# A change to a kernel

A Trainium2 kernel in raw Bass. Each change is traced through the code before it is run; then its result is given, and at the end why.

## The inputs

From the reference program:

~~~python
kernel_name = 'mk_gps_d1_gnn_r8_eb5b8d'
~~~

The reference program's inputs, by name, type and shape:

~~~text
x: float32 [6250, 256]
src: int32 [106250]
dst: int32 [106250]
L0_gnn_weight: float32 [256, 256]
L0_gnn_attn_l: float32 [4, 64]
L0_gnn_attn_r: float32 [4, 64]
L0_mix_Wqkv: float32 [256, 768]
L0_mix_Wproj: float32 [256, 256]
L0_mix_bproj: float32 [256]
L0_mix_ln_g: float32 [256]
L0_mix_ln_b: float32 [256]
L0_mix_Wg1: float32 [256, 64]
L0_mix_bg1: float32 [64]
L0_mix_Wg2: float32 [64, 256]
L0_mix_bg2: float32 [256]
L0_ffn_Wr: float32 [256, 8]
L0_ffn_br: float32 [8]
L0_ffn_ln_g: float32 [8, 256]
L0_ffn_ln_b: float32 [8, 256]
L0_ffn_W1: float32 [8, 256, 1024]
L0_ffn_b1: float32 [8, 1024]
L0_ffn_W2: float32 [8, 1024, 256]
L0_ffn_b2: float32 [8, 256]
~~~

## The kernel

This version passes the check below. Parts that the changes do not touch are left out, as marked.

~~~python
import concourse.bass as bass
from concourse import mybir
from contextlib import ExitStack
from collections import namedtuple
P = 128
N, C = 6250, 256
NT = 50
NP = NT * P
LAST = N // P
NK = C // P
HG, DG = 4, 64
DM = 32
GH = C // 4
NE, HID = 8, 1024
HJ = HID // 2
HC = HJ // P
FT = (2 * N + NE * (P - 1)) // P
ROW = C + 2 * HG
WM = C + ROW + GH
EPS = 1e-5
BIG = 3.0e38
Tile = namedtuple("Tile", "t u i")
def back(tile, lag):
    t, u = tile.t - lag, (tile.u - lag) % 2
    if isinstance(t, int) and not 0 <= t < NT:
        return None
    return Tile(t, u, tile.i + (tile.u - lag - u) // 2)
def sweep(eng, last_lag, step):
    lead = 2 * ((last_lag + 1) // 2)
    for s in range(lead):
        step(Tile(s, s % 2, s // 2))
    with eng.Fori(lead // 2, NT // 2) as i:
        for u in range(2):
            step(Tile(2 * i + u, u, i))
    for s in range(NT, NT + last_lag):
        step(Tile(s, s % 2, s // 2))
def done(tile):
    return tile.t + 3
def freed(tile):
    return tile.t + 1
def landed(tile, each=16):
    return tile.i * each + 2 * each
def left(tile, each=16):
    return tile.i * each + each
def gps_layer(nc, x, edges, wk, wqT, wv, wgnn, attn, wproj, bproj, vecs, wg1, bg1, wg2,
              wr, br, flng, flnb, w1, b1, w2, b2, out, xt_table, al_table, x4_table, xb_table):
    fp32, fp32r, i32 = mybir.dt.float32, mybir.dt.float32r, mybir.dt.int32
    ALU = mybir.AluOpType
    ACT = mybir.ActivationFunctionType
    AX = mybir.AxisListType
    ds = bass.ds
    with ExitStack() as ctx:
        def sb(name, shape, dt=fp32):
            return ctx.enter_context(nc.sbuf_tensor(name, shape, dt))
        with nc.sbuf_tensor("R1", [P, 2 * NK * NP], fp32) as R1:
            kT_all, v_all = R1[:, 0:NK * NP], R1[:, NK * NP:2 * NK * NP]
        w1_all = sb("w1_all", [P, NE * NK * HID])[:, :]
        w1_high, w1_low = sb("w1_high", [P, 2, NK * HID], fp32r), sb("w1_low", [P, 2, NK * HID], fp32r)
        xsT_high, xsT_low = sb("xsT_high", [P, 2, C], fp32r), sb("xsT_low", [P, 2, C], fp32r)
        R2 = sb("R2", [P, NE * NK * HID])
        xnT_all, hg_all = R2[:, 0:NK * NP], R2[:, NK * NP:NK * NP + NT * GH]
        w2_all = R2
        RA = sb("RA", [P, NK * WM + NK * C + 2 * C])
        wm = RA[:, 0:NK * WM].rearrange("p (k c) -> p k c", k=NK)
        wk_sb = RA[:, NK * WM:NK * (WM + C)].rearrange("p (k c) -> p k c", k=NK)
        attn_sb = RA[:, NK * (WM + C):NK * (WM + C) + 2 * C].rearrange("p (s c) -> p s c", s=2)
        b2_all = RA[:, 0:NE * C]
        R3 = sb("R3", [P, 5120])
        def pair(at, width):
            return R3[:, at:at + 2 * width].rearrange("p (u c) -> p u c", u=2)
        x_sb, xn, xnT, xt_sb = pair(0, C), pair(512, C), pair(1024, C), pair(1536, ROW)
        sg, og, x2, x4 = pair(2064, C), pair(2576, C), pair(3088, C), pair(3600, C)
        tmp, hgT, hgb, hgpre = pair(4112, DG), pair(4240, P), pair(4496, GH), pair(4624, GH)
        ek, ekT = sg, og
        ttb = R3[:, 1024:1024 + NE * P]
        rv, ohb, far = (R3[:, a:a + 4 * w].rearrange("p (b c) -> p b c", b=4) for a, w in ((0, 2 * FT), (1050, P), (1562, FT)))
        xs, xsT = R3[:, 0:C], R3[:, C:2 * C]
        hidT = R3[:, 512:512 + 2 * HID].rearrange("p (u c) -> p u c", u=2)
        y1, yw = R3[:, 3584:3584 + C], R3[:, 3840:3840 + C]
        wqT_sb = sb("wqT_sb", [P, NK, C])
        R4 = sb("R4", [P, 2 * NK * C])
        wproj_sb, m1 = (R4[:, j * NK * C:(j + 1) * NK * C].rearrange("p (k c) -> p k c", k=NK) for j in range(2))
        wg2_sb = sb("wg2_sb", [GH, C])
        bproj_sb, bg1_sb, br_sb = sb("bproj_sb", [P, C]), sb("bg1_sb", [P, GH]), sb("br_sb", [P, NE])
        vec = sb("vec", [P, 3, NK])
        wr_sb = sb("wr_sb", [P, NK, NE])
        flng_sb, flnb_sb = sb("flng_sb", [P, NK * NE]), sb("flnb_sb", [P, NK * NE])
        b1_sb = sb("b1_sb", [P, NE * 2 * HC])
        ident, ones, upper = sb("ident", [P, P]), sb("ones", [P, P]), sb("upper", [P, P])
        cols = sb("cols", [P, P])
        ctx_bd = sb("ctx_bd", [P, NK, P])
        edges_i = sb("edges_i", [P, NT * 2], i32)
        idx = sb("idx", [P, 4], i32)
        st, mv = sb("st", [P, 2, 6]), sb("mv", [P, 2, 2])
        va, rs, r2 = (sb(n, [P, 2, w]) for n, w in (("va", 3), ("rs", 3), ("r2", 1)))
# ... lines 96 to 99 left out
        TE = NT * NE
        logits = wqT_sb[:, :, :].rearrange("p k c -> p (k c)")[:, 0:TE]
        work, chosen, oh0, oh1 = (R3[:, 2048 + j * TE:2048 + (j + 1) * TE] for j in range(4))
        oh = [oh0, oh1]
        pos = R3[:, 2048 + 4 * TE:2048 + 5 * TE + NE]
        tok = R4[:, 0:16 * NT].rearrange("p (j t) -> p j t", t=NT)
        tok_i = R3[:, 4352:4352 + 6 * NT].bitcast(i32).rearrange("p (j t) -> p j t", t=NT)
        gidx, sidx, slot_w, te = (R3[:, 4652 + j * FT:4652 + (j + 1) * FT] for j in range(4))
# ... lines 108 to 110 left out
        small = sb("small", [P, 4, NE])
        small_i = sb("small_i", [P, 2, NE], i32)
        dummy = sb("dummy_row", [P, 1])
        zrow = sb("zrow", [P, C])
        bank = [ctx.enter_context(nc.psum_tensor(f"bank{b}", [P, 512], fp32)) for b in range(8)]
        at_start = {}
        def counts(prefix, names, start):
            made = [ctx.enter_context(nc.semaphore(f"{prefix}_{n}")) for n in names.split()]
            for s in made:
                at_start[id(s)] = (s, start)
            return made
        a_stats, a_mv, a_va, a_pow, a_r2, a_xn, a_tr, a_xnT, a_all, a_xb = counts(
            "a", "stats mv va pow r2 xn tr xnT all xb", 2)
        a_kmm, a_vmm, a_gmm, a_kc, a_vc, a_row, a_hg, a_gelu = counts(
            "a", "kmm vmm gmm kc vc row hg gelu", 2)
        k_exp, k_tr, k_cp, k_mm = counts("k", "exp tr cp mm", 2)
        b_omm, b_htr, b_hgT, b_gmm, b_sg, b_og, b_pmm = counts("b", "omm htr hgT gmm sg og pmm", 2)
        b_hgb, b_idx, b_al, b_lk, b_alpha, b_exp = counts("b", "hgb idx al lk alpha exp", 2)
        b_g0, b_g1, b_g2, b_gn, b_mix, b_x2, b_stats, b_mv = counts("b", "g0 g1 g2 gn mix x2 stats mv", 2)
        b_va, b_rstd, b_r2, b_x3, b_x4, b_tr, b_xnT, b_lmm, b_lc = counts(
            "b", "va rstd r2 x3 x4 tr xnT lmm lc", 2)
        t_oh, t_idx, t_mm = counts("t", "oh idx mm", 4)
        t_far, t_w = counts("t", "far0 far1 far2", 1), counts("t", "w0 w1 w2 w3", 1)
        f_gi, f_si, f_x, f_xe, f_xh, f_xl, f_h, f_ge, f_y, f_y1, f_yw = counts(
            "f", "gi si x xe xh xl hmm gelu ymm y1 yw", 1)
        f_wh, f_wl = counts("f", "wh0 wh1", 1), counts("f", "wl0 wl1", 1)
        a_in, a_xbo, b_in = counts("a", "in0 in1", 16), counts("a", "xbo0 xbo1", 16), counts("b", "in0 in1", 16)
        a_tab = counts("a", "tab0 tab1", 32)
        b_x2o, b_x4o = counts("b", "x2o0 x2o1", 16), counts("b", "x4o0 x4o1", 16)
        b_gat, (f_gat, f_add) = counts("b", "gat0 gat1", 0), counts("f", "gat add", 0)
        (s_w, s_pool, s_half, s_lnb, s_bg, s_bgc, s_prep, s_kmax, s_csum, s_ctx, s_m1, s_m1c, s_w1, s_w2, s_b2,
         s_r, s_chosen, s_tot, s_ttb, s_pos, s_diff, s_exp, s_low, s_table, s_slots, s_dummy) = counts(
            "s", "w pool half lnb bg bgc prep kmax csum ctx m1 m1c w1 w2 b2 r chosen tot ttb pos diff exp low table slots dummy", 0)
        s_held = counts("s", "held_dve held_pe held_pool", 0)
        block = ctx.enter_context(nc.Block())
        x_t, out_t, xt_t, al_t, x4_t, xb_t = (a.rearrange("(t p) c -> t p c", p=P)
                                        for a in (x, out, xt_table, al_table, x4_table, xb_table))
        def tile_of(all_tokens, k, tile):
            return all_tokens[:, ds(tile.t * P + k * NP, P)]
        @block.sync
        def _(sp):
            for t, a in ((wm[:, :, 0:C], wv), (wm[:, :, C:2 * C], wgnn), (wm[:, :, C + ROW:WM], wg1),
                         (wk_sb, wk), (attn_sb, attn), (wqT_sb, wqT), (wproj_sb, wproj), (wg2_sb, wg2),
                         (bproj_sb, bproj), (bg1_sb, bg1), (br_sb, br), (vec, vecs), (wr_sb, wr),
                         (flng_sb, flng), (flnb_sb, flnb), (b1_sb, b1), (edges_i, edges)):
                sp.dma_start(t if isinstance(t, bass.AP) else t[:], a).then_inc(s_w, 16)
            def load_a(s):
                sp.lower_val(s.t), sp.lower_val(freed(s)), sp.lower_val(landed(s))
                if e := back(s, 0):
                    sp.wait_ge(a_xn, freed(e))
                    sp.wait_ge(a_xb, freed(e))
                    sp.dma_start(x_sb[:, e.u, :], x_t[e.t, :, :]).then_inc(a_in[e.u], 16)
                if e := back(s, 1):
                    sp.lower_val(done(e)), sp.lower_val(e.t)
                    sp.wait_ge(a_xb, done(e))
                    sp.dma_start(xb_t[e.t, :, :], x2[:, e.u, :]).then_inc(a_xbo[e.u], 16)
            sweep(sp, 1, load_a)
            def rows_b(s):
                sp.lower_val(s.t), sp.lower_val(freed(s)), sp.lower_val(s.i)
                if e := back(s, 0):
                    sp.wait_ge(b_x2, freed(e))
                    sp.dma_start(x_sb[:, e.u, :], xb_t[e.t, :, :]).then_inc(b_in[e.u], 16)
                if e := back(s, 2):
                    sp.lower_val(done(e)), sp.lower_val(e.t)
                    sp.wait_ge(b_x2, done(e))
                    sp.dma_start(out_t[e.t, :, :], x2[:, e.u, :]).then_inc(b_x2o[e.u], 16)
                if e := back(s, 5):
                    sp.lower_val(done(e)), sp.lower_val(e.t)
                    sp.wait_ge(b_x4, done(e))
                    sp.dma_start(x4_t[e.t, :, :], x4[:, e.u, :]).then_inc(b_x4o[e.u], 16)
            sp.wait_ge(a_xn, NT + 2)
            for u in range(2):
                sp.wait_ge(a_xbo[u], 16 * (NT // 2 + 1))
            sweep(sp, 5, rows_b)
            sp.wait_ge(s_ctx, 1)
            sp.dma_start(w1_all, w1).then_inc(s_w1, 16)
            sp.dma_start(b2_all, b2).then_inc(s_b2, 16)
            sp.wait_ge(b_omm, NT + 2)
            sp.wait_ge(b_hgb, NT + 2)
            sp.dma_start(w2_all[:, :], w2).then_inc(s_w2, 16)
            sp.dma_start(out[NP:NP + P, :], zrow[:, :]).then_inc(s_dummy, 16)
            sp.wait_ge(s_dummy, 16)
            sp.wait_ge(f_add, 16 * FT)
            for u in range(2):
                sp.wait_ge(b_x2o[u], 16 * (NT // 2 + 1))
                sp.wait_ge(b_x4o[u], 16 * (NT // 2 + 1))
        @block.gpsimd
        def _(pool):
# ... lines 199 to 218 left out
            def power(s, va_sem, s_out, freed_by):
                pool.wait_ge(va_sem, done(s))
                pool.wait_ge(freed_by, freed(s))
                nc.gpsimd.tensor_tensor(rs[:, s.u, :], va[:, s.u, :], cexp[:, :], ALU.pow).then_inc(s_out, 1)
            def step_a(s):
                if back(s, 0):
                    pool.wait_ge(a_r2, freed(s))
                    power(s, a_va, a_pow, a_xn)
                if e := back(s, 1):
                    pool.wait_ge(a_pow, done(e))
                    pool.wait_ge(a_hg, freed(e))
                    nc.gpsimd.tensor_tensor(r2[:, e.u, :], rs[:, e.u, 1:2], rs[:, e.u, 2:3], ALU.mult).then_inc(a_r2, 1)
                if back(s, 0):
                    pool.wait_ge(a_in[s.u], landed(s))
                    pool.wait_ge(a_xbo[s.u], left(s))
                    nc.gpsimd.tensor_tensor(x2[:, s.u, :], x_sb[:, s.u, :], bproj_sb[:, :], ALU.add).then_inc(a_xb, 1)
# ... lines 235 to 239 left out
            def step_b(s):
                if e := back(s, 4):
                    power(e, b_va, b_rstd, b_r2)
                if back(s, 0):
# ... lines 244 to 247 left out
                    pool.sem_inc(s_held[2], 1)
                    nc.gpsimd.indirect_dma_start(out=xt_sb[:, u, :], out_offset=None, in_=xt_table,
                                                 in_offset=bass.IndirectOffsetOnAxis(ap=idx[:, 2 * u:2 * u + 1], axis=0)
                                                 ).then_inc(b_gat[u], 16)
                    nc.gpsimd.indirect_dma_start(out=g2[:, u, :], out_offset=None, in_=al_table,
                                                 in_offset=bass.IndirectOffsetOnAxis(ap=idx[:, 2 * u + 1:2 * u + 2], axis=0)
                                                 ).then_inc(b_gat[u], 16)
            sweep(pool, 4, step_b)
            pool.wait_ge(b_omm, NT + 2)
            pool.wait_ge(b_pmm, NT + 2)
            nc.gpsimd.iota(tok[:, 0, :], pattern=[[P, NT]], base=0, channel_multiplier=1,
                           allow_small_or_imprecise_dtypes=True).then_inc(s_pool, 1)
            pool.wait_ge(s_slots, 1)
            for u in range(2):
                pool.wait_ge(b_x2o[u], 16 * (NT // 2 + 1))
                pool.wait_ge(b_x4o[u], 16 * (NT // 2 + 1))
            pool.wait_ge(s_dummy, 16)
            def gather(t):
                pool.wait_ge(f_x, t + 1)
                nc.gpsimd.tensor_copy(idx[:, 0:1], gidx[:, ds(t, 1)]).then_inc(f_gi, 1)
                pool.wait_ge(f_gi, t + 2)
                pool.sem_inc(s_held[2], 1)
                nc.gpsimd.indirect_dma_start(out=xs, out_offset=None, in_=x4_table,
                                             in_offset=bass.IndirectOffsetOnAxis(ap=idx[:, 0:1], axis=0)
                                             ).then_inc(f_gat, 16)
            def add(t):
                if not (isinstance(t, int) and t == 0):
                    pool.wait_ge(f_add, 16 * t)
                nc.gpsimd.tensor_copy(idx[:, 1:2], sidx[:, ds(t, 1)]).then_inc(f_si, 1)
                pool.wait_ge(f_si, t + 2)
                pool.wait_ge(f_yw, t + 2)
                pool.sem_inc(s_held[2], 1)
                nc.gpsimd.indirect_dma_start(out=out, out_offset=bass.IndirectOffsetOnAxis(ap=idx[:, 1:2], axis=0),
                                             in_=yw, in_offset=None, compute_op=ALU.add).then_inc(f_add, 16)
            for t in range(3):
                gather(t)
            add(0)
            with pool.Fori(3, FT) as t:
                gather(t)
                add(t - 2)
            add(FT - 2)
            add(FT - 1)
        @block.scalar
        def _(act):
            def step_a(s):
                if back(s, 0):
                    act.wait_ge(a_tr, done(s))
                    act.wait_ge(a_gmm, freed(s))
                    nc.scalar.copy(xnT[:, s.u, :], bank[s.u][:, 0:C]).then_inc(a_xnT, 1)
                if e := back(s, 1):
                    u = e.u
                    act.wait_ge(a_kmm, done(e))
                    nc.scalar.copy(kT_all.rearrange("p (k n) -> p k n", k=NK)[:, :, ds(e.t * P, P)],
                                   bank[2 + u][:, 0:C].rearrange("p (k n) -> p k n", k=NK)).then_inc(a_kc, 1)
                    act.wait_ge(a_vmm, done(e))
                    nc.scalar.copy(v_all[:, ds(e.t * C, C)], bank[4 + u][:, 0:C]).then_inc(a_vc, 1)
                if e := back(s, 0):
                    nc.scalar.copy(xnT_all.rearrange("p (k n) -> p k n", k=NK)[:, :, ds(e.t * P, P)],
                                   bank[e.u][:, 0:C].rearrange("p (k n) -> p k n", k=NK)).then_inc(a_all, 1)
                if e := back(s, 3):
                    u = e.u
                    act.wait_ge(a_row, done(e))
                    act.dma_start(xt_t[e.t, :, :], xt_sb[:, u, :]).then_inc(a_tab[u], 16)
                    act.dma_start(al_t[e.t, :, :], xt_sb[:, u, C:C + HG]).then_inc(a_tab[u], 16)
                    act.wait_ge(a_hg, done(e))
                    nc.scalar.activation(hg_all[:, ds(e.t * GH, GH)], hgpre[:, u, :], ACT.Gelu).then_inc(a_gelu, 1)
            sweep(act, 3, step_a)
            act.wait_ge(s_kmax, 3)
            def step_k(s):
                act.wait_ge(k_tr, freed(s))
                for f in range(NK):
                    last = nc.scalar.activation(ek[:, s.u, f * P:(f + 1) * P], tile_of(kT_all, f, s), ACT.Exp,
                                                bias=nkmax[:, f:f + 1], accum_out=ksum[:, ds(s.t + f * NT, 1)])
                last.then_inc(k_exp, 1)
            sweep(act, 0, step_k)
            act.wait_ge(s_m1, 1)
            nc.scalar.copy(m1[:, :, :].rearrange("p k c -> p (k c)"), bank[4][:, 0:NK * C]).then_inc(s_m1c, 1)
            act.wait_ge(a_gelu, NT + 2)
            act.wait_ge(s_half, 2)
            def step_b(s):
                if e := back(s, 8):
                    act.wait_ge(b_lmm, done(e))
                    nc.scalar.copy(logits[:, ds(e.t * NE, NE)], bank[6 + e.u][:, C:C + NE]).then_inc(b_lc, 1)
                if e := back(s, 2):
                    act.wait_ge(b_alpha, done(e))
# ... lines 333 to 335 left out
                if e := back(s, 0):
                    act.wait_ge(b_htr, freed(e))
                    nc.scalar.copy(hgb[:, e.u, :], hg_all[:, ds(e.t * GH, GH)]).then_inc(b_hgb, 1)
                if e := back(s, 2):
                    act.wait_ge(b_exp, done(e))
                    act.wait_ge(b_x2, freed(e))
                    nc.scalar.activation(tmp[:, e.u, :], xt_sb[:, e.u, 0:DG], ACT.Copy, scale=sm[:, e.u, 0:1]).then_inc(b_g0, 1)
                if e := back(s, 2):
                    act.wait_ge(b_gmm, done(e))
                    act.wait_ge(b_og, freed(e))
                    for f in range(NK):
                        last = nc.scalar.activation(sg[:, e.u, f * P:(f + 1) * P], bank[2 + e.u][:, P * (f + 1):P * (f + 2)],
                                                    ACT.Tanh, bias=vec[:, 2, f:f + 1], scale=0.5)
                    last.then_inc(b_sg, 1)
                if e := back(s, 1):
                    act.wait_ge(b_htr, done(e))
                    act.wait_ge(b_gmm, freed(e))
                    nc.scalar.copy(hgT[0:GH, e.u, :], bank[2 + e.u][0:GH, 0:P]).then_inc(b_hgT, 1)
                if e := back(s, 6):
                    act.wait_ge(b_x3, done(e))
# ... lines 356 to 359 left out
                    act.wait_ge(b_lmm, freed(e))
                    nc.scalar.copy(xnT[:, e.u, :], bank[6 + e.u][:, 0:C]).then_inc(b_xnT, 1)
            sweep(act, 8, step_b)
            act.wait_ge(s_diff, 1)
            nc.scalar.activation(tok[:, 4, :], tok[:, 3, :], ACT.Exp).then_inc(s_exp, 1)
            act.wait_ge(s_low, 1)
            def distance(i, b):
                act.wait_ge(t_mm, 4 * i + b + 1)
                nc.scalar.activation(far[:, b, :], cols[:, 0:FT], ACT.Abs, scale=-1.0,
                                     bias=tok[:, 12 + 2 * (b % 2), ds(2 * i + b // 2, 1)]).then_inc(t_far[b], 1)
            def weight(i, b):
                act.wait_ge(t_far[b], i + 2)
                nc.scalar.activation(rv[:, b, FT:2 * FT], far[:, b, :], ACT.Relu, scale=tok[:, 9 + b % 2, ds(2 * i + b // 2, 1)],
                                     bias=tok[:, 5 + b % 2, ds(2 * i + b // 2, 1)]).then_inc(t_w[b], 1)
            with act.Fori(0, NT // 2) as i:
                distance(i, 0)
                distance(i, 1)
                weight(i, 0)
                distance(i, 2)
                weight(i, 1)
                weight(i, 2)
            act.wait_ge(s_slots, 1)
            def rows(t, u, e):
                act.wait_ge(f_x, t + 2)
                act.wait_ge(f_xl, t + 1)
                for k in range(NK):
                    last = nc.scalar.activation(xsT[:, k * P:(k + 1) * P], bank[0][:, k * P:(k + 1) * P], ACT.Identity,
                                                scale=flng_sb[:, ds(e + k * NE, 1)], bias=flnb_sb[:, ds(e + k * NE, 1)])
                last.then_inc(f_xe, 1)
                act.wait_ge(f_xe, t + 2)
                if not (isinstance(t, int) and t < 2):
                    act.wait_ge(f_h, t)
                nc.scalar.copy(xsT_high[:, u, :], xsT).then_inc(f_xh, 1)
                for k in range(NK):
                    nc.scalar.copy(w1_high[:, u, k * HID:(k + 1) * HID], w1_all[:, ds(e * (NK * HID) + k * HID, HID)]
                                   ).then_inc(f_wh[k], 1)
            def gelu(t, u, e):
                act.wait_ge(f_h, t + 2)
                if not (isinstance(t, int) and t < 2):
                    act.wait_ge(f_y, t)
                for c in range(2 * HC):
                    last = nc.scalar.activation(hidT[:, u, c * P:(c + 1) * P], bank[4 + 2 * u + c // HC][:, ds(c % HC * P, P)],
                                                ACT.Gelu, bias=b1_sb[:, ds(e * (2 * HC) + c, 1)])
                last.then_inc(f_ge, 1)
            def expert(t):
                return act.value_load(te[0:1, ds(t, 1)], min_val=0, max_val=NE - 1)
            def step_f(t, u, last=False):
                if not last:
                    rows(t + 1, 1 - u, expert(t + 1))
                gelu(t, u, expert(t))
            act.wait_ge(s_w1, 16)
            rows(0, 0, expert(0))
            step_f(0, 0)
            step_f(1, 1)
            with act.Fori(1, FT // 2) as i:
                step_f(2 * i, 0)
                step_f(2 * i + 1, 1)
            step_f(FT - 1, 0, last=True)
        @block.vector
        def _(dve):
            chained = [0]
            def link(ins):
                chained[0] += 1
                ins.then_inc(s_r, 1)
                dve.wait_ge(s_r, chained[0])
            dve.wait_ge(s_w, 17 * 16)
            dve.wait_ge(s_pool, 12)
            nc.vector.tensor_scalar(vec[:, 2, :], vec[:, 2, :], 0.5, None, ALU.mult).then_inc(s_half, 1)
            nc.vector.tensor_scalar(wproj_sb[:, :, :], wproj_sb[:, :, :], 0.5, None, ALU.mult).then_inc(s_half, 1)
            for k in range(NK):
                for s in range(2):
                    link(nc.vector.tensor_tensor(sg[:, 0, :], wm[:, k, C:2 * C], attn_sb[:, s, :], ALU.mult))
                    link(nc.vector.tensor_reduce(wm[:, k, 2 * C + s * HG:2 * C + (s + 1) * HG],
                                                 sg[:, 0, :].rearrange("p (h d) -> p h d", h=HG), AX.X, ALU.add))
            for k in range(NK):
                nc.vector.tensor_copy(R3[:, 512 + k * P:512 + (k + 1) * P],
                                      vec[:, 1, k:k + 1].to_broadcast([P, P])).then_inc(s_lnb, 1)
            dve.wait_ge(s_bg, 1)
            nc.vector.tensor_tensor(bg1_sb[:, :], bg1_sb[:, :], bank[0][:, 0:GH], ALU.add).then_inc(s_prep, 1)
            for k in range(NK):
                nc.vector.tensor_scalar(wm[:, k, C + ROW:WM], wm[:, k, C + ROW:WM], vec[:, 0, k:k + 1], None,
                                        ALU.mult).then_inc(s_prep, 1)
            dve.wait_ge(s_prep, 1 + NK)
            def variances(s, mv_sem, s_out):
                u = s.u
                dve.wait_ge(mv_sem, done(s))
                nc.vector.tensor_scalar(va[:, u, 0:2], mv[:, u, 1:2].to_broadcast([P, 2]), EPS, None, ALU.add)
                nc.vector.tensor_scalar(va[:, u, 2:3], mv[:, u, 1:2], 1.0 + EPS, EPS * EPS, ALU.mult, ALU.add
                                        ).then_inc(s_out, 1)
            def stats_a(s):
                u = s.u
                dve.wait_ge(a_in[u], landed(s))
                nc.vector.bn_stats(st[:, u, :], x_sb[:, u, :]).then_inc(a_stats, 1)
                dve.wait_ge(a_stats, done(s))
                dve.wait_ge(a_pow, freed(s))
                dve.sem_inc(s_held[0], 1)
                nc.vector.bn_aggr(mv[:, u, :], st[:, u, :]).then_inc(a_mv, 1)
                variances(s, a_mv, a_va)
            def norm_a(s):
                u = s.u
                dve.wait_ge(a_pow, done(s))
                dve.wait_ge(a_tr, freed(s))
                nc.vector.tensor_scalar(xn[:, u, :], x_sb[:, u, :], mv[:, u, 0:1], rs[:, u, 0:1],
                                        ALU.subtract, ALU.mult).then_inc(a_xn, 1)
            def take_a(s):
                u = s.u
                dve.wait_ge(a_kc, done(s))
                nc.vector.tensor_reduce(kmax[:, :, ds(s.t, 1)],
                                        kT_all.rearrange("p (k n) -> p k n", k=NK)[:, :, ds(s.t * P, P)], AX.X, ALU.max)
                dve.wait_ge(a_gmm, done(s))
                dve.wait_ge(a_tab[u], left(s, 32))
                nc.vector.tensor_copy(xt_sb[:, u, :], bank[6 + u][:, 0:ROW]).then_inc(a_row, 1)
                dve.wait_ge(a_gelu, freed(s))
                dve.wait_ge(a_r2, done(s))
                nc.vector.scalar_tensor_tensor(out=hgpre[:, u, :], in0=bank[6 + u][:, ROW:ROW + GH], scalar=r2[:, u, :],
                                               in1=bg1_sb[:, :], op0=ALU.mult, op1=ALU.add).then_inc(a_hg, 1)
            def step_a(s):
                if e := back(s, 1):
                    norm_a(e)
                if back(s, 0):
                    stats_a(s)
                if e := back(s, 3):
                    take_a(e)
# ... lines 483 to 487 left out
            nc.vector.tensor_reduce(nkmax[:, :], kmax[:, :, 0:LAST + 1], AX.X, ALU.max, negate=True).then_inc(s_kmax, 1)
            nc.vector.memset(kv[:, :, N:NP], -1e30).then_inc(s_kmax, 1)
            def step_k(s):
                dve.wait_ge(k_tr, done(s))
                dve.wait_ge(k_mm, freed(s))
                nc.vector.tensor_copy(ekT[:, s.u, :], bank[s.u][:, 0:C]).then_inc(k_cp, 1)
# ... lines 494 to 503 left out
            def mix_b(e):
                dve.wait_ge(b_pmm, done(e))
                dve.wait_ge(b_in[e.u], landed(e))
                nc.vector.tensor_tensor(x_sb[:, e.u, :], bank[4 + e.u][:, 0:C], x_sb[:, e.u, :], ALU.add).then_inc(b_mix, 1)
            def x2_b(e):
                dve.wait_ge(b_mix, done(e))
                dve.wait_ge(b_x2o[e.u], left(e))
                dve.wait_ge(b_gn, done(e))
                nc.vector.scalar_tensor_tensor(out=x2[:, e.u, :].rearrange("p (h d) -> p h d", h=HG),
                                               in0=tmp[:, e.u, :].unsqueeze(1).to_broadcast([P, HG, DG]),
                                               scalar=lg[:, e.u, 10:11],
                                               in1=x_sb[:, e.u, :].rearrange("p (h d) -> p h d", h=HG),
                                               op0=ALU.mult, op1=ALU.add).then_inc(b_x2, 1)
            def stats_b(e):
                dve.wait_ge(b_x2, done(e))
                nc.vector.bn_stats(st[:, e.u, :], x2[:, e.u, :]).then_inc(b_stats, 1)
            def aggr_b(e):
                dve.wait_ge(b_stats, done(e))
                dve.wait_ge(b_rstd, freed(e))
                dve.sem_inc(s_held[0], 1)
                nc.vector.bn_aggr(mv[:, e.u, :], st[:, e.u, :]).then_inc(b_mv, 1)
            def alpha_b(e):
                dve.wait_ge(b_gat[e.u], e.i * 32 + 32)
                dve.wait_ge(b_exp, freed(e))
                nc.vector.tensor_tensor(lg[:, e.u, 0:HG], g2[:, e.u, :], xt_sb[:, e.u, C + HG:ROW], ALU.add).then_inc(b_al, 1)
            def leaky_b(e):
                dve.wait_ge(b_al, done(e))
                nc.vector.scalar_tensor_tensor(out=lg[:, e.u, HG:2 * HG], in0=lg[:, e.u, 0:HG], scalar=0.01,
                                               in1=lg[:, e.u, 0:HG], op0=ALU.mult, op1=ALU.max).then_inc(b_lk, 1)
            def most_b(e):
                dve.wait_ge(b_lk, done(e))
                nc.vector.tensor_reduce(lg[:, e.u, 8:9], lg[:, e.u, HG:2 * HG], AX.X, ALU.max, negate=True
                                        ).then_inc(b_alpha, 1)
            def gate_b(e):
                dve.wait_ge(b_omm, done(e))
                dve.wait_ge(b_sg, done(e))
                dve.wait_ge(b_pmm, freed(e))
                nc.vector.scalar_tensor_tensor(out=og[:, e.u, :], in0=sg[:, e.u, :], scalar=1.0, in1=bank[e.u][:, 0:C],
                                               op0=ALU.add, op1=ALU.mult).then_inc(b_og, 1)
            def head_b(e, h, before, after):
                dve.wait_ge(before, done(e))
                if h == 1:
                    nc.vector.reciprocal(lg[:, e.u, 10:11], lg[:, e.u, 9:10])
                nc.vector.scalar_tensor_tensor(out=tmp[:, e.u, :], in0=xt_sb[:, e.u, h * DG:(h + 1) * DG],
                                               scalar=sm[:, e.u, h:h + 1], in1=tmp[:, e.u, :],
                                               op0=ALU.mult, op1=ALU.add).then_inc(after, 1)
            def norm_b(e):
                u = e.u
                dve.wait_ge(b_rstd, done(e))
                dve.wait_ge(b_tr, freed(e))
                dve.wait_ge(b_x4, freed(e))
                nc.vector.tensor_scalar(xn[:, u, :], x2[:, u, :], mv[:, u, 0:1], rs[:, u, 0:1],
                                        ALU.subtract, ALU.mult).then_inc(b_x3, 1)
                nc.vector.tensor_tensor(r2[:, u, :], rs[:, u, 1:2], rs[:, u, 2:3], ALU.mult).then_inc(b_r2, 1)
            def step_b(s):
                e1, e2, e3, e5 = (back(s, lag) for lag in (1, 2, 3, 5))
# ... lines 560 to 592 left out
            TOK, M, D, DIFF, EXP, W, SLOT = 0, 1, 2, 3, 4, 5, 7
# ... lines 594 to 607 left out
            link(nc.vector.tensor_tensor(te3(chosen), te3(chosen), wide(tok[:, M, :]), ALU.mult))
            nc.vector.tensor_tensor(tok[:, DIFF, :], tok[:, 10, :], tok[:, 9, :], ALU.subtract).then_inc(s_diff, 1)
            dve.sem_inc(s_chosen, 1)
            dve.wait_ge(s_exp, 1)
# ... lines 612 to 639 left out
            for k in range(2):
# ... lines 641 to 649 left out
                link(nc.vector.tensor_copy(tok[:, 12 + 2 * k, :], hi))
            link(nc.vector.tensor_scalar(tok[:, DIFF, :], tok[:, TOK, :], 1.0, None, ALU.add))
            dve.sem_inc(s_low, 1)
            def onehots(s, b, k, t):
                dve.wait_ge(t_mm, s + 1)
                nc.vector.tensor_scalar(ohb[:, b, :], cols[:, :], tok[:, 11 + 2 * k, ds(t, 1)], None,
                                        ALU.is_equal).then_inc(t_oh, 1)
                nc.vector.tensor_scalar(rv[:, b, 0:FT], cols[:, 0:FT], tok[:, 12 + 2 * k, ds(t, 1)],
                                        tok[:, DIFF, ds(t, 1)], ALU.is_equal, ALU.mult).then_inc(t_idx, 1)
                if b == 3:
                    nc.vector.tensor_scalar(rv[:, b, FT:2 * FT], cols[:, 0:FT], tok[:, 12 + 2 * k, ds(t, 1)],
                                            tok[:, W + k, ds(t, 1)], ALU.is_equal, ALU.mult).then_inc(t_w[b], 1)
            with dve.Fori(0, NT // 2) as i:
                for b in range(4):
                    onehots(4 * i + b, b, b % 2, 2 * i + b // 2)
            dve.wait_ge(s_table, 1)
            link(nc.vector.tensor_scalar(sl[:, 0, :], bank[2][:, 0:FT], 1.0, None, ALU.subtract))
            link(nc.vector.tensor_copy(slot_w, bank[2][:, FT:2 * FT]))
            link(nc.vector.tensor_scalar(gidx, sl[:, 0, :], 0.0, None, ALU.max))
            link(nc.vector.tensor_scalar(sl[:, 1, :], sl[:, 0, :], 0.0, None, ALU.is_lt))
            nc.vector.scalar_tensor_tensor(out=sidx, in0=sl[:, 1, :], scalar=dummy[:, 0:1], in1=sl[:, 0, :],
                                           op0=ALU.mult, op1=ALU.add).then_inc(s_slots, 1)
            dve.wait_ge(s_w1, 16)
            dve.wait_ge(s_b2, 16)
            def rest(t, u):
                dve.wait_ge(f_xh, t + 2)
                nc.vector.tensor_tensor(xsT_low[:, u, :], xsT, xsT_high[:, u, :], ALU.subtract).then_inc(f_xl, 1)
                e = expert(t)
                for k in range(NK):
                    dve.wait_ge(f_wh[k], t + 2)
                    nc.vector.tensor_tensor(w1_low[:, u, k * HID:(k + 1) * HID], w1_all[:, ds(e * (NK * HID) + k * HID, HID)],
                                            w1_high[:, u, k * HID:(k + 1) * HID], ALU.subtract).then_inc(f_wl[k], 1)
            def result(t, u):
                dve.wait_ge(f_y, t + 2)
                dve.wait_ge(f_yw, t + 1)
                nc.vector.tensor_tensor(y1, bank[1 + u][:, 0:C], b2_all[:, ds(expert(t) * C, C)], ALU.add).then_inc(f_y1, 1)
                dve.wait_ge(f_y1, t + 2)
                if not (isinstance(t, int) and t == 0):
                    dve.wait_ge(f_add, 16 * t)
                nc.vector.tensor_scalar(yw, y1, slot_w[:, ds(t, 1)], None, ALU.mult).then_inc(f_yw, 1)
            def expert(t):
                return dve.value_load(te[0:1, ds(t, 1)], min_val=0, max_val=NE - 1)
            rest(0, 0)
            rest(1, 1)
            rest(2, 0)
            result(0, 0)
            with dve.Fori(1, FT // 2) as i:
                rest(2 * i + 1, 1)
                result(2 * i - 1, 1)
                rest(2 * i + 2, 0)
                result(2 * i, 0)
            result(FT - 2, 1)
            result(FT - 1, 0)
        @block.tensor
        def _(pe):
            pe.wait_ge(s_lnb, NK)
            for k in range(NK):
                mm = nc.tensor.matmul(bank[0][:, 0:GH], R3[:, 512 + k * P:512 + (k + 1) * P], wm[:, k, C + ROW:WM],
                                      start=(k == 0), stop=(k == NK - 1))
            mm.then_inc(s_bg, 1)
            pe.wait_ge(s_prep, 1 + NK)
            def turn(out, src, s_out):
                for k in range(NK):
                    mm = nc.tensor.transpose(out[:, k * P:(k + 1) * P], src[:, k * P:(k + 1) * P], ident[:, :])
                mm.then_inc(s_out, 1)
            def project_a(s):
# ... lines 716 to 718 left out
                for f in range(NK):
                    for k in range(NK):
                        mm = nc.tensor.matmul(bank[2 + u][:, f * P:(f + 1) * P], wk_sb[:, k, f * P:(f + 1) * P],
                                              xnT[:, u, k * P:(k + 1) * P], start=(k == 0), stop=(k == NK - 1))
                mm.then_inc(a_kmm, 1)
# ... lines 724 to 733 left out
            def step_a(s):
                if e := back(s, 0):
                    pe.wait_ge(a_xn, done(e))
                    pe.wait_ge(a_all, freed(e))
                    turn(bank[e.u], xn[:, e.u, :], a_tr)
                if e := back(s, 1):
                    project_a(e)
            sweep(pe, 1, step_a)
            def zeros(outs, **flags):
                for o in outs:
                    mm = nc.tensor.matmul(o, zrow[:, 0:P], zrow[:, 0:o.shape[1]], **flags)
                return mm
            def step_k(s):
                if e := back(s, 0):
                    pe.wait_ge(k_exp, done(e))
                    pe.wait_ge(k_cp, freed(e))
                    turn(bank[e.u], ek[:, e.u, :], k_tr)
                if e := back(s, 1):
                    pe.wait_ge(k_cp, done(e))
                    for f in range(NK):
                        mm = nc.tensor.matmul(bank[2 + f][:, 0:P], ekT[:, e.u, f * P:(f + 1) * P],
                                              v_all[:, ds(e.t * C + f * P, P)], start=False, stop=False)
                    mm.then_inc(k_mm, 1)
# ... lines 757 to 759 left out
            sweep(pe, 1, step_k)
            zeros(sums, start=False, stop=True).then_inc(s_csum, 1)
            pe.wait_ge(s_ctx, 1)
            for k in range(NK):
# ... lines 764 to 769 left out
            def step_b(s):
# ... lines 771 to 788 left out
                if e := back(s, 0):
                    pe.wait_ge(b_hgb, done(e))
                    pe.wait_ge(b_sg, freed(e))
                    pe.sem_inc(s_held[1], 1)
                    nc.tensor.transpose(bank[2 + e.u][0:GH, 0:P], hgb[:, e.u, :], ident[:, :]).then_inc(b_htr, 1)
                if e := back(s, 7):
                    pe.wait_ge(b_xnT, done(e))
# ... lines 796 to 808 left out
            for e in range(NE):
                mm = nc.tensor.matmul(bank[0][0:NT, e:e + 1], ch3[:, :, e], ones[:, 0:1], start=True, stop=True)
            mm.then_inc(s_tot, 1)
            pe.wait_ge(s_ttb, 1)
            for e in range(NE):
                at = e * (NT + 1)
                nc.tensor.matmul(bank[1][:, at:at + NT + 1], ttb[0:NT, e * P:(e + 1) * P], upper[0:NT, 0:NT + 1],
                                 start=True, stop=False)
                mm = nc.tensor.matmul(bank[1][:, at:at + NT], upper[:, :], ch3[:, :, e], start=False, stop=True)
            mm.then_inc(s_pos, 1)
            table = bank[2][:, 0:2 * FT]
            zeros([table], start=True, stop=False)
            with pe.Fori(0, NT // 2) as i:
                for b in range(4):
                    s = 4 * i + b
                    pe.wait_ge(t_oh, s + 5)
                    pe.wait_ge(t_idx, s + 5)
                    pe.wait_ge(t_w[b], i + 2)
                    nc.tensor.matmul(table, ohb[:, b, :], rv[:, b, :], start=False, stop=False).then_inc(t_mm, 1)
            zeros([table], start=False, stop=True).then_inc(s_table, 1)
            def rows(t):
                pe.wait_ge(f_gat, 16 * t + 16)
                pe.wait_ge(f_xe, t + 1)
                turn(bank[0], xs, f_x)
            def hidden(t, u):
                pe.wait_ge(f_xl, t + 2)
                for k in range(NK):
                    pe.wait_ge(f_wl[k], t + 2)
                if not (isinstance(t, int) and t < 2):
                    pe.wait_ge(f_ge, t)
                for c in range(2 * HC):
                    out = bank[4 + 2 * u + c // HC][:, c % HC * P:(c % HC + 1) * P]
                    for k in range(NK):
                        x_high, x_low = (a[:, u, k * P:(k + 1) * P] for a in (xsT_high, xsT_low))
                        w_high, w_low = (a[:, u, k * HID + c * P:k * HID + (c + 1) * P] for a in (w1_high, w1_low))
                        nc.tensor.matmul(out, w_high, x_high, start=(k == 0), stop=False)
                        nc.tensor.matmul(out, w_high, x_low, start=False, stop=False)
                        mm = nc.tensor.matmul(out, w_low, x_high, start=False, stop=(k == NK - 1))
                mm.then_inc(f_h, 1)
            def second(t, u):
                e = pe.value_load(te[0:1, ds(t, 1)], min_val=0, max_val=NE - 1)
                pe.wait_ge(f_ge, t + 2)
                if not (isinstance(t, int) and t < 2):
                    pe.wait_ge(f_y1, t)
                for c in range(2 * HC):
                    mm = nc.tensor.matmul(bank[1 + u][:, 0:C], hidT[:, u, c * P:(c + 1) * P],
                                          w2_all[:, ds(e * (2 * HC * C) + c * C, C)], start=(c == 0), stop=(c == 2 * HC - 1))
                mm.then_inc(f_y, 1)
            pe.wait_ge(s_w2, 16)
            pe.wait_ge(s_slots, 1)
            rows(0)
            rows(1)
            hidden(0, 0)
            rows(2)
            hidden(1, 1)
            second(0, 0)
            with pe.Fori(1, FT // 2) as i:
                rows(2 * i + 1)
                hidden(2 * i, 0)
                second(2 * i - 1, 1)
                rows(2 * i + 2)
                hidden(2 * i + 1, 1)
                second(2 * i, 0)
# ... lines 872 to 874 left out
def kernel(x, src, dst, L0_gnn_weight, L0_gnn_attn_l, L0_gnn_attn_r, L0_mix_Wqkv, L0_mix_Wproj, L0_mix_bproj,
# ... lines 876 to 880 left out
    def chunks(w):
        w = np.asarray(w)
        return w.reshape(-1, P, w.shape[-1]).transpose(1, 0, 2)
    def rows(v):
        v = np.asarray(v).reshape(1, -1)
        return np.broadcast_to(v, (P, v.shape[1]))
    def columns(v):
        v = np.asarray(v)
        v = v.reshape(-1, NK, P).transpose(2, 1, 0)
        return v.reshape(P, -1)
    def tokens(a):
        padded = np.zeros(NP, np.asarray(a).dtype)
        padded[:N] = np.asarray(a)[:N]
        return padded.reshape(NT, P).T
# ... lines 895 to 912 left out
    args = {k: nc.dram_tensor(k + "_in", a.shape, mybir.dt.from_np(a.dtype), kind="ExternalInput").ap()
            for k, a in arrays.items()}
    fp32 = mybir.dt.float32
    args["out"] = nc.dram_tensor("rows_out", (NP + P, C), fp32, kind="ExternalOutput").ap()
    for name, shape in (("xt_table", (NP, ROW)), ("al_table", (NP, HG)), ("x4_table", (NP, C)),
                        ("xb_table", (NP, C))):
        args[name] = nc.dram_tensor(name, shape, fp32, kind="Internal").ap()
# ... lines 920 to 923 left out
~~~

## The check

Each version is built for the chip and then run in the instruction-level simulator with its race detector on. The run must end, and the outputs must be finite and agree with the reference within bounds. A version can fail by a data race, a semaphore race, a deadlock, NaN or inf, wrong values, a read of memory that it has not written, or a refusal by the build. The simulator fills memory that was never written with NaN and refuses most reads of bytes that still belong to an earlier tile.

## Change 1, to the kernel above

~~~diff
--- before.py
+++ after.py
@@ -44,7 +44,7 @@
     return tile.i * each + each
 def gps_layer(nc, x, edges, wk, wqT, wv, wgnn, attn, wproj, bproj, vecs, wg1, bg1, wg2,
               wr, br, flng, flnb, w1, b1, w2, b2, out, xt_table, al_table, x4_table, xb_table):
-    fp32, fp32r, i32 = mybir.dt.float32, mybir.dt.float32r, mybir.dt.int32
+    fp32, i32 = mybir.dt.float32, mybir.dt.int32
     ALU = mybir.AluOpType
     ACT = mybir.ActivationFunctionType
     AX = mybir.AxisListType
@@ -55,8 +55,7 @@
         with nc.sbuf_tensor("R1", [P, 2 * NK * NP], fp32) as R1:
             kT_all, v_all = R1[:, 0:NK * NP], R1[:, NK * NP:2 * NK * NP]
         w1_all = sb("w1_all", [P, NE * NK * HID])[:, :]
-        w1_high, w1_low = sb("w1_high", [P, 2, NK * HID], fp32r), sb("w1_low", [P, 2, NK * HID], fp32r)
-        xsT_high, xsT_low = sb("xsT_high", [P, 2, C], fp32r), sb("xsT_low", [P, 2, C], fp32r)
+        w1_tile = sb("w1_tile", [P, 2, NK * HID])
         R2 = sb("R2", [P, NE * NK * HID])
         xnT_all, hg_all = R2[:, 0:NK * NP], R2[:, NK * NP:NK * NP + NT * GH]
         w2_all = R2
@@ -74,9 +73,9 @@
         ek, ekT = sg, og
         ttb = R3[:, 1024:1024 + NE * P]
         rv, ohb, far = (R3[:, a:a + 4 * w].rearrange("p (b c) -> p b c", b=4) for a, w in ((0, 2 * FT), (1050, P), (1562, FT)))
-        xs, xsT = R3[:, 0:C], R3[:, C:2 * C]
+        xs = R3[:, 0:C]
         hidT = R3[:, 512:512 + 2 * HID].rearrange("p (u c) -> p u c", u=2)
-        y1, yw = R3[:, 3584:3584 + C], R3[:, 3840:3840 + C]
+        xsT, yw, y1 = pair(2560, C), pair(3072, C), R3[:, 3584:3584 + C]
         wqT_sb = sb("wqT_sb", [P, NK, C])
         R4 = sb("R4", [P, 2 * NK * C])
         wproj_sb, m1 = (R4[:, j * NK * C:(j + 1) * NK * C].rearrange("p (k c) -> p k c", k=NK) for j in range(2))
@@ -131,9 +130,8 @@
             "b", "va rstd r2 x3 x4 tr xnT lmm lc", 2)
         t_oh, t_idx, t_mm = counts("t", "oh idx mm", 4)
         t_far, t_w = counts("t", "far0 far1 far2", 1), counts("t", "w0 w1 w2 w3", 1)
-        f_gi, f_si, f_x, f_xe, f_xh, f_xl, f_h, f_ge, f_y, f_y1, f_yw = counts(
-            "f", "gi si x xe xh xl hmm gelu ymm y1 yw", 1)
-        f_wh, f_wl = counts("f", "wh0 wh1", 1), counts("f", "wl0 wl1", 1)
+        f_gi, f_si, f_x, f_xe, f_h, f_ge, f_y, f_y1, f_yw = counts("f", "gi si x xe hmm gelu ymm y1 yw", 1)
+        f_w1 = counts("f", "w1a w1b", 1)
         a_in, a_xbo, b_in = counts("a", "in0 in1", 16), counts("a", "xbo0 xbo1", 16), counts("b", "in0 in1", 16)
         a_tab = counts("a", "tab0 tab1", 32)
         b_x2o, b_x4o = counts("b", "x2o0 x2o1", 16), counts("b", "x4o0 x4o1", 16)
@@ -270,7 +268,7 @@
                 nc.gpsimd.indirect_dma_start(out=xs, out_offset=None, in_=x4_table,
                                              in_offset=bass.IndirectOffsetOnAxis(ap=idx[:, 0:1], axis=0)
                                              ).then_inc(f_gat, 16)
-            def add(t):
+            def add(t, u):
                 if not (isinstance(t, int) and t == 0):
                     pool.wait_ge(f_add, 16 * t)
                 nc.gpsimd.tensor_copy(idx[:, 1:2], sidx[:, ds(t, 1)]).then_inc(f_si, 1)
@@ -278,15 +276,16 @@
                 pool.wait_ge(f_yw, t + 2)
                 pool.sem_inc(s_held[2], 1)
                 nc.gpsimd.indirect_dma_start(out=out, out_offset=bass.IndirectOffsetOnAxis(ap=idx[:, 1:2], axis=0),
-                                             in_=yw, in_offset=None, compute_op=ALU.add).then_inc(f_add, 16)
+                                             in_=yw[:, u, :], in_offset=None, compute_op=ALU.add).then_inc(f_add, 16)
             for t in range(3):
                 gather(t)
-            add(0)
-            with pool.Fori(3, FT) as t:
-                gather(t)
-                add(t - 2)
-            add(FT - 2)
-            add(FT - 1)
+            with pool.Fori(1, FT // 2) as i:
+                gather(2 * i + 1)
+                add(2 * i - 2, 0)
+                gather(2 * i + 2)
+                add(2 * i - 1, 1)
+            for t in range(FT - 3, FT):
+                add(t, t % 2)
         @block.scalar
         def _(act):
             def step_a(s):
@@ -379,20 +378,16 @@
                 weight(i, 1)
                 weight(i, 2)
             act.wait_ge(s_slots, 1)
+            def w1_chunk(t, u, e):
+                if not (isinstance(t, int) and t < 2):
+                    act.wait_ge(f_h, t)
+                nc.scalar.copy(w1_tile[:, u, 0:HID], w1_all[:, ds(e * (NK * HID), HID)]).then_inc(f_w1[0], 1)
             def rows(t, u, e):
                 act.wait_ge(f_x, t + 2)
-                act.wait_ge(f_xl, t + 1)
                 for k in range(NK):
-                    last = nc.scalar.activation(xsT[:, k * P:(k + 1) * P], bank[0][:, k * P:(k + 1) * P], ACT.Identity,
+                    last = nc.scalar.activation(xsT[:, u, k * P:(k + 1) * P], bank[0][:, k * P:(k + 1) * P], ACT.Identity,
                                                 scale=flng_sb[:, ds(e + k * NE, 1)], bias=flnb_sb[:, ds(e + k * NE, 1)])
                 last.then_inc(f_xe, 1)
-                act.wait_ge(f_xe, t + 2)
-                if not (isinstance(t, int) and t < 2):
-                    act.wait_ge(f_h, t)
-                nc.scalar.copy(xsT_high[:, u, :], xsT).then_inc(f_xh, 1)
-                for k in range(NK):
-                    nc.scalar.copy(w1_high[:, u, k * HID:(k + 1) * HID], w1_all[:, ds(e * (NK * HID) + k * HID, HID)]
-                                   ).then_inc(f_wh[k], 1)
             def gelu(t, u, e):
                 act.wait_ge(f_h, t + 2)
                 if not (isinstance(t, int) and t < 2):
@@ -405,9 +400,12 @@
                 return act.value_load(te[0:1, ds(t, 1)], min_val=0, max_val=NE - 1)
             def step_f(t, u, last=False):
                 if not last:
-                    rows(t + 1, 1 - u, expert(t + 1))
+                    e = expert(t + 1)
+                    w1_chunk(t + 1, 1 - u, e)
+                    rows(t + 1, 1 - u, e)
                 gelu(t, u, expert(t))
             act.wait_ge(s_w1, 16)
+            w1_chunk(0, 0, expert(0))
             rows(0, 0, expert(0))
             step_f(0, 0)
             step_f(1, 1)
@@ -671,32 +669,29 @@
                                            op0=ALU.mult, op1=ALU.add).then_inc(s_slots, 1)
             dve.wait_ge(s_w1, 16)
             dve.wait_ge(s_b2, 16)
-            def rest(t, u):
-                dve.wait_ge(f_xh, t + 2)
-                nc.vector.tensor_tensor(xsT_low[:, u, :], xsT, xsT_high[:, u, :], ALU.subtract).then_inc(f_xl, 1)
-                e = expert(t)
-                for k in range(NK):
-                    dve.wait_ge(f_wh[k], t + 2)
-                    nc.vector.tensor_tensor(w1_low[:, u, k * HID:(k + 1) * HID], w1_all[:, ds(e * (NK * HID) + k * HID, HID)],
-                                            w1_high[:, u, k * HID:(k + 1) * HID], ALU.subtract).then_inc(f_wl[k], 1)
+            def w1_chunk(t, u):
+                if not (isinstance(t, int) and t < 2):
+                    dve.wait_ge(f_h, t)
+                nc.vector.tensor_copy(w1_tile[:, u, HID:2 * HID], w1_all[:, ds(expert(t) * (NK * HID) + HID, HID)]
+                                      ).then_inc(f_w1[1], 1)
             def result(t, u):
                 dve.wait_ge(f_y, t + 2)
                 dve.wait_ge(f_yw, t + 1)
                 nc.vector.tensor_tensor(y1, bank[1 + u][:, 0:C], b2_all[:, ds(expert(t) * C, C)], ALU.add).then_inc(f_y1, 1)
                 dve.wait_ge(f_y1, t + 2)
-                if not (isinstance(t, int) and t == 0):
-                    dve.wait_ge(f_add, 16 * t)
-                nc.vector.tensor_scalar(yw, y1, slot_w[:, ds(t, 1)], None, ALU.mult).then_inc(f_yw, 1)
+                if not (isinstance(t, int) and t < 2):
+                    dve.wait_ge(f_add, 16 * t - 16)
+                nc.vector.tensor_scalar(yw[:, u, :], y1, slot_w[:, ds(t, 1)], None, ALU.mult).then_inc(f_yw, 1)
             def expert(t):
                 return dve.value_load(te[0:1, ds(t, 1)], min_val=0, max_val=NE - 1)
-            rest(0, 0)
-            rest(1, 1)
-            rest(2, 0)
+            w1_chunk(0, 0)
+            w1_chunk(1, 1)
+            w1_chunk(2, 0)
             result(0, 0)
             with dve.Fori(1, FT // 2) as i:
-                rest(2 * i + 1, 1)
+                w1_chunk(2 * i + 1, 1)
                 result(2 * i - 1, 1)
-                rest(2 * i + 2, 0)
+                w1_chunk(2 * i + 2, 0)
                 result(2 * i, 0)
             result(FT - 2, 1)
             result(FT - 1, 0)
@@ -831,19 +826,16 @@
                 pe.wait_ge(f_xe, t + 1)
                 turn(bank[0], xs, f_x)
             def hidden(t, u):
-                pe.wait_ge(f_xl, t + 2)
+                pe.wait_ge(f_xe, t + 2)
                 for k in range(NK):
-                    pe.wait_ge(f_wl[k], t + 2)
+                    pe.wait_ge(f_w1[k], t + 2)
                 if not (isinstance(t, int) and t < 2):
                     pe.wait_ge(f_ge, t)
                 for c in range(2 * HC):
-                    out = bank[4 + 2 * u + c // HC][:, c % HC * P:(c % HC + 1) * P]
                     for k in range(NK):
-                        x_high, x_low = (a[:, u, k * P:(k + 1) * P] for a in (xsT_high, xsT_low))
-                        w_high, w_low = (a[:, u, k * HID + c * P:k * HID + (c + 1) * P] for a in (w1_high, w1_low))
-                        nc.tensor.matmul(out, w_high, x_high, start=(k == 0), stop=False)
-                        nc.tensor.matmul(out, w_high, x_low, start=False, stop=False)
-                        mm = nc.tensor.matmul(out, w_low, x_high, start=False, stop=(k == NK - 1))
+                        mm = nc.tensor.matmul(bank[4 + 2 * u + c // HC][:, c % HC * P:(c % HC + 1) * P],
+                                              w1_tile[:, u, k * HID + c * P:k * HID + (c + 1) * P],
+                                              xsT[:, u, k * P:(k + 1) * P], start=(k == 0), stop=(k == NK - 1))
                 mm.then_inc(f_h, 1)
             def second(t, u):
                 e = pe.value_load(te[0:1, ds(t, 1)], min_val=0, max_val=NE - 1)
~~~

### Trace

1. Hunks in order.
 - The dtype line loses `fp32r`.
 - Four tensors, `w1_high`, `w1_low`, `xsT_high` and `xsT_low`, become one, `w1_tile` [P, 2, 2048] fp32. They are allocated between R1 and `R2`.
 - `xsT` moves to a pair at R3 2560:3072, and `yw` becomes a pair at 3072:3584. `y1` stays at 3584:3840.
 - Semaphores `f_xh`, `f_xl`, `f_wh`, `f_wl` go and `f_w1` (start 1) comes.
 - Pool: `add(t, u)` reads `yw[:, u, :]`, and its loop is unrolled by two with gather first.
 - Scalar: `w1_chunk` copies the k=0 half of w1, and `rows` writes `xsT[:, u]`.
 - Vector: `w1_chunk` copies the k=1 half, and `result` waits for `f_add` at `16 * t - 16`.
 - Tensor: `hidden` uses plain fp32 operands, with two matmuls per chunk instead of six.

2. Pool loop. FT = (12500 + 1016) // 128 = 105, so FT // 2 = 52 and i runs 1..51.
 - First trip: gather(3), add(0, 0), gather(4), add(1, 1).
 - Middle trip, i=26: gather(53), add(50, 0), gather(54), add(51, 1).
 - Last trip: gather(103), add(100, 0), gather(104), add(101, 1). The tail runs add 102, 103, 104 with slots 0, 1, 0.
 - Every index is covered once and the parities match `result`. At i=1 the wait of add(0) is for 0, which is already met.

3. Can gather(3) before add(0) lock up?
 - gather(3) waits for `f_x` at 4, which rows(2) on the tensor engine gives. rows(2) needs f_gat 48 and f_xe 3, from gathers 0..2 and the Scalar rows(1).
 - gather(4) follows add(0), which needs f_yw 2. That comes from result(0), from second(0), which the tensor engine issues before rows(3).
 - In general gather(2i+2) follows add(2i-2), whose second(2i-2) ends the preceding tensor trip. No cycle appears.

4. Reuse of `yw`. result(t) writes slot t%2, last read by add(t-2).
 - `dve.wait_ge(f_add, 16 * t - 16)` needs t-1 completed adds, 0..t-2.
 - Adds are serial through `pool.wait_ge(f_add, 16 * t)`, so a later DMA cannot fill the count early. For t=2 it waits for 16; for t=104, 1648.
 - `y1` is guarded by `dve.wait_ge(f_yw, t + 1)`.

5. Reuse of `xsT` and `w1_tile`. The removed blocks took the waits on `f_xl` and `f_xh` with them.
 - Slot u for tile t was last read by hidden(t-2). `act.wait_ge(f_h, t)` sits in the Scalar `w1_chunk`, ahead of `rows` on the same engine. f_h starts at 1, so the value t means hidden 0..t-2 are done.
 - The Vector chunk has the same wait.
 - `hidden` waits for f_xe and both f_w1 at t+2. Bank 0 is guarded by `pe.wait_ge(f_xe, t + 1)`.

6. New R3 addresses. hidT ends at 512 + 2048 = 2560, so xsT adjoins it without overlap. yw ends where y1 starts.
 - Columns 2560:3584 earlier held `chosen`, `oh0`, `oh1`, `og`, `x2` and the last columns of `sg`.
 - The first xsT write follows `act.wait_ge(s_slots, 1)` and f_x, which descends from the pool's wait on `b_x2o`.
 - Some route-phase readers are in left-out lines; the printed chain gives no fault.

7. Does the shorter allocation list move anything? The R1 line matters: `with nc.sbuf_tensor("R1", ...) as R1:` closes after its one body line, so its space is freed while `kT_all` and `v_all` are still used. The tensors that follow are placed on top of it.
 - R1 holds 2 * 2 * 6400 = 25600 words, 102400 bytes per partition.
 - Before: w1_all 65536 + w1_high 16384 + w1_low 16384 + xsT_high 2048 + xsT_low 2048 = 102400 bytes. That fills R1 exactly, and R2 began just past it.
 - After: 65536 + 16384 = 81920 bytes. R2 now starts 20480 bytes inside R1.

8. Could the allocator leave R1's space unused instead? R1 102400 + the five tensors 102400 + R2 65536 = 270336 bytes, above the 229376 active bytes that the Trainium skill's SBUF page gives per partition. The passing kernel fits only by reuse. No printed line pads the gap, and no tensor printed ahead of R1 changes the difference.

9. What shares those 5120 words? R1 words 20480..25599 are `v_all` words 7680..12799, which is v tiles 30..49. R2 words 0..5119 are `xnT_all` for k=0, tiles 0..39.
 - Both are written in Scalar `step_a`: `nc.scalar.copy(v_all[:, ds(e.t * C, C)], ...)` and the copy into `xnT_all`.
 - v tile 30 covers xnT k=0 of tiles 0 and 1. v tile 40 covers tiles 20 and 21. v tile 49 covers tiles 38 and 39.
 - v tile τ is written at step τ+1. The tiles 2(τ-30) and 2(τ-30)+1 were written at or before steps 38 and 39 for τ=49, and earlier for the rest. So v always lands last.

10. Is this a race first? Both writers are the Scalar engine, far apart, with cross-engine waits between (`pe.wait_ge(a_all, freed(e))`, then `act.wait_ge(a_vmm, done(e))`). In `step_k`, `v_all` is read in its intact final form after those writes. The tensor engine's phase-b work follows s_ctx. The printed waits order these accesses, so the overlap is an ordered overwrite. The bytes are all written, and no deallocated-tile rule for raw tensors is in evidence: the passing kernel already uses freed R1 under w1_all.

11. Who consumes the damaged data? `xnT_all` is saved for phase b, and R2 is replaced by w2 only after `sp.wait_ge(b_omm, NT + 2)`, so the b_omm matmuls are its reader. Their lines, in `step_b`, are left out, but no other printed use explains the store and that wait. For tiles 0..39 the first 128 features are replaced by v rows of other tokens. The attention output for about 5120 of 6250 tokens becomes wrong, then x2, the routing and the experts. The values are ordinary v numbers, so they stay finite.

12. Remaining places. The w1 DMA covers only R1's first 65536 bytes, after `s_ctx`. w1_tile at 65536:81920 overlays v tiles 14..29, whose last use ends before s_ctx. fp32 matmul operands agree in dtype. hg_all starts at R2 word 12800, outside the overlap.

13. Weighing: the expert pipeline's waits all close. The shrunken allocation sliding R2 into live R1 is certain on every schedule and damages normalised activations silently. A race report is the lesser possibility. The forecast is a finished run with finite, wrong outputs.

Verdict before the run: it gives wrong values (chance of passing: 5 in 100).

### Result

The version read memory that it had not written, or went out of bounds.

~~~text
RuntimeError: Attempt to read data for sbuf tensor R2 (id: 9) accessed memory that's potentially conflicting with
  - R1 (line 55, 
~~~

## Trying a fix

Step 7 found it: R2 of the message (id 9) starts 20480 bytes inside R1 (line 55), and the cut message refuses step 11's likely reader. Step 10 missed that rule. The repair must reserve those 5120 words ahead of R2; R3 cannot fill them, being live beside v_all.

~~~diff
--- before.py
+++ after.py
@@ -57,4 +57,5 @@
         w1_all = sb("w1_all", [P, NE * NK * HID])[:, :]
         w1_tile = sb("w1_tile", [P, 2, NK * HID])
+        sb("r1_rest", [P, 2 * NK * NP - NE * NK * HID - 2 * NK * HID])
         R2 = sb("R2", [P, NE * NK * HID])
         xnT_all, hg_all = R2[:, 0:NK * NP], R2[:, NK * NP:NK * NP + NT * GH]
~~~

The three tensors over R1 now total 16384 + 4096 + 5120 = 25600 words, exactly R1, so R2 and all later tensors return to the addresses of the passing kernel and the space total is unchanged. The new expert pipeline has not yet run past the fault: the wait of result(1) for f_add at 0 and the moved xsT and yw could hide a second one. The printed waits close, so a pass is likely. Chance of passing: 86 in 100.

The patched version passed the check.

The pass confirms that the fault was R2 lying inside R1 and that 5120 reserved words end it; the patched version was not run on a chip. This is a cure: the shared bytes, the last 20480 of R1 in each partition, are gone, not hidden. Reserving words ahead of R2 is one repair, not one that "must" be made: R1, and after it `w1_all` and `w1_tile`, could instead be allocated behind every tensor that is live beside R1's views (not run). It gives up the 20480 bytes that the change had saved. The cause's reader of R2 rests on left-out lines, and the run did not name it. The wait at 0 in `result(1)` and the moved `xsT` and `yw` passed, though none was tested alone.

## Why change 1 failed

The deciding rule comes from the stated check: most reads through one tensor of bytes last written through another are refused, even where semaphores order the two. Before the change, `w1_all` and the four split tensors filled the freed range exactly, so no phase-a tensor shared bytes with the live views `kT_all` and `v_all`. On a chip the code's arithmetic gives the same overwrite, so normalised activations would be lost (not run).

The trace in hindsight. Steps 7 to 9 hold. Step 10 went wrong: "no deallocated-tile rule for raw tensors is in evidence: the passing kernel already uses freed R1 under w1_all". The check says that the simulator "refuses most reads of bytes that still belong to an earlier tile", and nothing there exempts raw tensors. The passing kernel is no counterexample: its `w1` DMA, issued after `sp.wait_ge(s_ctx, 1)`, rewrites the bytes before they are read through `w1_all`. In the failing version `v_all` wrote the shared bytes last, as step 9's "v always lands last" already showed, and the read comes through R2.

Step 13 therefore took the run to its end with finite, wrong values, where the read stops it first.

To carry over. When a change alters tensors allocated after a scope that closes while its views stay in use, add up the bytes laid over the freed range and see which live tensor slides in. Most reads through one tensor's name of bytes last written through the other's are refused before any wrong value is compared.
